# A change to a kernel

A Trainium2 kernel in raw Bass. Each change is traced through the code before it is run; then its result is given, and at the end why.

## The inputs

From the reference program:

~~~python
kernel_name = 'mk_vit_tower_d1_tok_img512_r4_a38f97'
~~~

The reference program's inputs, by name, type and shape:

~~~text
x: float32 [128, 64, 64, 3]
L0_tok_conv_w: float32 [16, 16, 15, 128]
L0_tok_conv_b: float32 [128]
L0_tok_gamma: float32 [128]
L0_tok_beta: float32 [128]
L0_tok_dense_w: float32 [128, 128]
L0_tok_dense_b: float32 [128]
L0_attn_wq: float32 [128, 128]
L0_attn_bq: float32 [128]
L0_attn_wk: float32 [128, 128]
L0_attn_bk: float32 [128]
L0_attn_wv: float32 [128, 128]
L0_attn_bv: float32 [128]
L0_attn_wg: float32 [128, 128]
L0_attn_bg: float32 [128]
L0_ffn_gate_w: float32 [64, 128]
L0_ffn_w1: float32 [64, 128, 64]
L0_ffn_w3: float32 [64, 128, 64]
L0_ffn_w2: float32 [64, 64, 128]
L0_ffn_sw1: float32 [128, 128]
L0_ffn_sw3: float32 [128, 128]
L0_ffn_sw2: float32 [128, 128]
~~~

## The kernel

This version passes the check below. Parts that the changes do not touch are left out, as marked.

~~~python
from contextlib import ExitStack
import numpy as np
import concourse.bass as bass
from concourse import mybir
F32 = mybir.dt.float32
BF16 = mybir.dt.bfloat16
I32 = mybir.dt.int32
U32 = mybir.dt.uint32
ALU = mybir.AluOpType
ACT = mybir.ActivationFunctionType
AX = mybir.AxisListType
P = 128
IMAGES, SIDE, CH = 128, 64, 3
PATCH = 16
GRID = SIDE // PATCH
T = GRID * GRID
TOKENS = IMAGES * T
NT = TOKENS // P
TG = 4
NG = NT // TG
GN = TG * P
TS = 2
NS = NT // TS
GB = IMAGES // NG
KP = PATCH * PATCH * CH
NCH = KP // P
NL = 3
HC = NCH // NL
EDGE = PATCH * CH
# ... lines 30 to 35 stand in the diff
HID = 64
BLK = 128
EG = 4
NEG = NE // EG
# ... lines 40 to 49 stand in the diff
    center = ident - np.float32(1.0 / P)
    gam = (1.0 - 2.0 ** (-5.0 - np.arange(HEADS, dtype=np.float32))).astype(np.float32)
    j, i = np.arange(P)[:, None], np.arange(P)[None, :]
    keep = (j // T == i // T) & (j >= i)
    decay = np.zeros((P, HEADS, P), np.float32)
# ... lines 55 to 57 left out
    before = (j < i).astype(np.float32)
    expert = np.broadcast_to(np.arange(NE, dtype=np.float32), (P, NE))
    left = np.broadcast_to(NE - np.arange(NE, dtype=np.float32), (P, NE))
# ... lines 61 to 63 left out
NC_CONST = 3 * P + 2 * NE + QM + HEADS * P
def tower(nc, xp, xe, wp, we, sq, w13, w2, vecs, rows, cst, out):
    ctx = ExitStack()
    with ctx:
        def sb(name, shape, dt=F32):
            return ctx.enter_context(nc.sbuf_tensor(name, shape, dt))
        def sem(name):
            return ctx.enter_context(nc.semaphore(name))
        buf = nc.dram_tensor("expert_rows", (ROWS, P), F32, kind="Internal").ap()
        C = sb("C", [P, NC_CONST])
        ident = C[:, 0:P]
        center = C[:, P:2 * P]
        before_f = C[:, 2 * P:3 * P]
        expert = C[:, 3 * P:3 * P + NE]
        left = C[:, 3 * P + NE:3 * P + 2 * NE]
        head = C[:, 3 * P + 2 * NE:3 * P + 2 * NE + QM]
        decay = C[:, 3 * P + 2 * NE + QM:NC_CONST]
        V = sb("V", [P, 5])
        conv_b, gamma, beta, bq, bk = (V[:, n:n + 1] for n in range(5))
        R = sb("R", [P, 3 * P])
        vg_bias, dense_bias = R[:, 0:2 * P], R[:, 2 * P:3 * P]
        SQ = sb("SQ", [P, 8 * P + NE])
        dw, wq, wk, wvg, s1, s3, s2, gw = (SQ[:, a:b] for a, b in (
# ... lines 87 to 90 left out
        WP = late_half[:, 0:NCH * 5 * P].rearrange("p (l s c d) -> p l s c d", l=NL, s=5, c=HC)
        W = sb("W", [P, NCH, P])
        WE = sb("WE", [2 * EDGE, 2, P])
        gdw = sb("gdw", [P, P])
        WD = sb("WD", [P, P])
        betab = sb("betab", [P, P])
        cvec = sb("cvec", [P, P])
# ... lines 98 to 104 stand in the diff
        X = sb("X", [P, 2, NCH, GN])
# ... lines 106 to 138 stand in the diff
        xb = sb("xb", [P, NW + 1, EG, P])
        w13o = sb("w13o", [P, EG, P])
        w2o = sb("w2o", [P, EG, P])
        xbT = sb("xbT", [P, 2, EG, BLK])
        gs = sb("gs", [P, 2, EG * BLK])
# ... lines 144 to 147 left out
        ovv = sb("ovv", [P, NE])
        ovw = sb("ovw", [P, NE])
# ... lines 150 to 152 left out
        ovexp = sb("ovexp", [P, NOV], I32)
        ovm = sb("ovm", [P, NOV])
        ova = sb("ova", [P, NOV])
        ovc = sb("ovc", [P, 8])
        ovs = sb("ovs", [P, 1])
# ... lines 158 to 164 stand in the diff
        Y = bank[4:6]
        SH1, SH3 = CONV[:, 0:TS * P], CONV[:, TS * P:2 * TS * P]
        c_in, decay_in, v_in, r_in, sq_in, we_in = (sem(n) for n in (
# ... lines 168 to 188 stand in the diff
        dve_step, pool_step = sem("dve_step"), sem("pool_step")
        count_ps, list_ready = sem("count_ps"), sem("list_ready")
        xb_in = [sem(f"xb_in{n}") for n in range(NW + 1)]
        w13_in, w2_in = [sem(f"w13_in{n}") for n in range(NWL)], [sem(f"w2_in{n}") for n in range(NWL)]
        ow_in = sem("ow_in")
        xbT_ps, xbT_ready, gu_ps, gs_ready, hT_ready, ey_ps, ys_ready = (sem(n) for n in (
            "xbT_ps", "xbT_ready", "gu_ps", "gs_ready", "hT_ready", "ey_ps", "ys_ready"))
        put, put_over, put_late = [sem(f"put{n}") for n in range(NY)], sem("put_over"), sem("put_late")
        sh_ps, shg_ready, shT_ready, so_ps, so_ready = (sem(n) for n in (
            "sh_ps", "shg_ready", "shT_ready", "so_ps", "so_ready"))
        pr_in = [sem(f"pr_in{n}") for n in range(NS)]
# ... lines 200 to 207 left out
        def run_before(g):
            return g + 1 if g < OVER else g + 2
# ... lines 210 to 216 stand in the diff
        def first_blocks(g):
            return buf[g * EG * CAP:(g + 1) * EG * CAP].rearrange("(e s) w -> s e w", e=EG)[0:BLK]
        @block.sync
        def _(sp):
            def load_group(g):
                if g >= 2:
                    sp.wait_ge(conv_ps, g - 1)
# ... lines 224 to 228 left out
                sp.dma_start(XE[:, g % 2], xe[g]).then_inc(x_in[g % 2][NL], 16)
            load_group(0)
            sp.dma_start(WE[:, :, :], we.rearrange("(c k) d -> k c d", k=2 * EDGE)).then_inc(we_in, 16)
            sp.dma_start(V[:, :], vecs).then_inc(v_in, 16)
            sp.dma_start(SQ[:, :], sq).then_inc(sq_in, 16)
            sp.dma_start(C[:, 0:NC_CONST - HEADS * P], cst[:, 0:NC_CONST - HEADS * P]).then_inc(c_in, 16)
            sp.dma_start(R[:, :], rows.partition_broadcast(P)).then_inc(r_in, 16)
# ... lines 236 to 243 stand in the diff
                sp.dma_start(main[:, n * FILLR:(n + 1) * FILLR], fill[:, :, :]).then_inc(filled, 16)
            load_group(3)
            for n in range(SPARES):
                sp.dma_start(spare[:, n * FILLR:(n + 1) * FILLR], fill[:, :, :]).then_inc(spare_filled, 16)
            def load_weights():
                for n in range(NWL):
                    c = slice(n * WEX, (n + 1) * WEX)
                    sp.dma_start(EW[:, 0, c], w13[c].rearrange("e d n -> d e n")).then_inc(w13_in[n], 16)
                sp.wait_ge(w_ready, NL)
# ... lines 253 to 304 left out
        def _(pe):
            def conv(g, j):
# ... lines 307 to 318 left out
                mm = nc.tensor.matmul(CONV[:, :], w, x, start=(j == 0), stop=(j == NCH + 1))
                if j == NCH + 1:
                    mm.then_inc(conv_ps, 1)
            def embed(t):
                pe.wait_ge(yT_ready, t // TG + 1)
                if t >= 1:
                    pe.wait_ge(h_ready, t)
# ... lines 326 to 391 stand in the diff
                    pe.wait_ge(so_ready, p)
                x = x2T[:, p * TS:(p + 1) * TS].rearrange("p t n -> p (t n)")
                nc.tensor.matmul(SH1, s1, x, start=True, stop=True)
                nc.tensor.matmul(SH3, s3, x, start=True, stop=True).then_inc(sh_ps, 1)
            def shared_down(p):
                pe.wait_ge(shT_ready, p + 1)
                for n in range(TS):
                    mm = nc.tensor.matmul(SH1[:, n * P:(n + 1) * P], shT[:, n], s2, start=True, stop=True)
# ... lines 400 to 406 left out
            nc.tensor.matmul(VG[:, 0:P], betab[:, :], dw, start=True, stop=True).then_inc(wd_ps, 1)
            pe.wait_ge(wd_ready, 1)
            pe.wait_ge(cvec_ready, 1)
            def conv_step(i, n):
                g, j = (i + 1) // TG + 1, 2 * ((i + 1) % TG) + n
                if i == 0:
                    conv(g, n)
                if g < NG:
# ... lines 415 to 441 stand in the diff
                if not first:
                    pe.wait_ge(xbT_ready, q - back + 1)
                for e in range(EG):
                    mm = nc.tensor.transpose(XT[u][:, e * BLK:(e + 1) * BLK], xb[:, v, e], ident)
                mm.then_inc(xbT_ps, 1)
            def gate_up(q, u, w, first=False, back=2):
# ... lines 448 to 450 left out
                for e in range(EG):
                    mm = nc.tensor.matmul(GU[u][:, e * BLK:(e + 1) * BLK], w[:, e], xbT[:, u, e],
                                          start=True, stop=True)
                mm.then_inc(gu_ps, 1)
            def down(q, u, w, first=False, back=2):
# ... lines 456 to 458 left out
                for e in range(EG):
                    mm = nc.tensor.matmul(Y[u][:, e * P:(e + 1) * P], hT[HID:P, u, e], w[HID:P, e],
# ... lines 461 to 496 left out
        def _(act):
            def evac_y(g):
                act.wait_ge(conv_ps, g + 1)
                if g == 0:
                    act.wait_ge(v_in, 16)
                if g >= 2:
                    act.wait_ge(y_ps, TG * (g - 1))
# ... lines 504 to 539 stand in the diff
                    act.wait_ge(shT_ready, p)
                nc.scalar.activation(shg[:, :], SH1, ACT.Silu).then_inc(shg_ready, 1)
            evac_y(0)
# ... lines 543 to 559 stand in the diff
                    act.wait_ge(gu_ps, q - back + 1)
                nc.scalar.activation(xbT[:, u].rearrange("p e s -> p (e s)"), XT[u][:, :], ACT.Copy
                                     ).then_inc(xbT_ready, 1)
            def gate(q, u, v=0, first=False, back=2):
# ... lines 564 to 566 left out
                nc.scalar.activation(gs[HID:P, u], GU[u][0:HID, :], ACT.Silu).then_inc(gs_ready, 1)
# ... lines 568 to 580 left out
        def _(dve):
            steps = [0]
            def own(ins):
                steps[0] += 1
                ins.then_inc(dve_step, 1)
                dve.wait_ge(dve_step, steps[0])
            for n in range(NL):
# ... lines 588 to 590 left out
                for s in range(2, 5):
                    ins = nc.vector.tensor_tensor(W[:, c], W[:, c], WP[:, n, s], ALU.add)
# ... lines 593 to 600 left out
            dve.wait_ge(c_in, 16)
            nc.vector.tensor_copy(before[:, :], before_f).then_inc(before_ready, 1)
            nc.vector.tensor_scalar(bqm[:, :], head, bq, None, ALU.mult).then_inc(bqm_ready, 1)
            dve.wait_ge(r_in, 16)
            dve.wait_ge(wd_ps, 1)
            nc.vector.tensor_tensor(cvec[:, :], VG[:, 0:P], dense_bias, ALU.add).then_inc(cvec_ready, 1)
            def step(ins):
# ... lines 608 to 720 stand in the diff
                    dve.wait_ge(so_ps, p)
                nc.vector.tensor_tensor(shT[:, :].rearrange("p t n -> p (t n)"), SH3, shg[:, :],
                                        ALU.mult).then_inc(shT_ready, 1)
            def shared_add(p):
                dve.wait_ge(so_ps, p + 1)
# ... lines 726 to 743 stand in the diff
                own(nc.vector.max(ovl[:, 8 * n:8 * n + 8], src[:, :]))
                if n < NOV // 8 - 1:
                    own(nc.vector.match_replace(dst[:, :], ovl[:, 8 * n:8 * n + 8], src[:, :], 0.0))
            own(nc.vector.tensor_scalar(ovf[:, :], ovl[:, :], -1.0, float(NE), ALU.mult, ALU.add))
            nc.vector.tensor_scalar(ovm[:, :], ovl[:, :], 0.5, None, ALU.is_gt)
            own(nc.vector.tensor_scalar(ova[:, :], expert[:, 0:NOV], -1.0, -float(BLK), ALU.add, ALU.mult))
            own(nc.vector.tensor_tensor(ovm[:, :], ovm[:, :], ova[:, :], ALU.mult))
            own(nc.vector.scalar_tensor_tensor(out=ovm[:, :], in0=expert[:, 0:NOV], scalar=float(BLK),
                                               in1=ovm[:, :], op0=ALU.mult, op1=ALU.add))
            nc.vector.scalar_tensor_tensor(out=ovrow[:, :], in0=ovf[:, :], scalar=float(CAP),
                                           in1=ovm[:, :], op0=ALU.mult, op1=ALU.add)
            nc.vector.tensor_scalar(ovexp[:, :], ovf[:, :], float(NE - 1), None, ALU.min)
# ... lines 756 to 761 stand in the diff
                    dve.wait_ge(ey_ps, q - back + 1)
                nc.vector.tensor_tensor(hT[HID:P, u].rearrange("p e s -> p (e s)"), GU[u][HID:P, :],
                                        gs[HID:P, u], ALU.mult).then_inc(hT_ready, 1)
# ... lines 765 to 787 left out
            for p in range(NS):
                dve.wait_ge(pr_in[p], 16 * TOPK * TS)
                dve.wait_ge(so_ready, p + 1)
                for k in range(TOPK):
                    for t in range(p * TS, (p + 1) * TS):
                        ins = nc.vector.scalar_tensor_tensor(out=h[:, t], in0=pr[:, t, k], scalar=pw[:, t, k:k + 1],
# ... lines 794 to 796 left out
                    if k < TOPK - 1:
                        dve.wait_ge(dve_step, last)
                ins.then_inc(fin_ready, 1)
        @block.gpsimd
        def _(pool):
            steps = [0]
            def own(ins):
# ... lines 804 to 819 stand in the diff
                    pool.wait_ge(pos_ps, t - 1)
# ... lines 821 to 853 stand in the diff
            more = pool.value_load(ovn[0:1, 0:1], min_val=0, max_val=NOV // EG - 1)
            for n in range(MORE):
                with pool.If(more > n):
                    pool.wait_ge(put_over, 16 * EG * (n + 2))
            pool.wait_ge(put_over, 16 * EG)
# ... lines 859 to 871 stand in the diff
    import concourse.bacc as bacc
    from concourse.bass_utils import run_bass_kernel_spmd
    x = np.asarray(x)
    img = x.reshape(NG, GB, GRID, PATCH, GRID, PATCH, CH).transpose(0, 3, 5, 6, 2, 4, 1)
# ... lines 876 to 897 left out
    rows = np.concatenate([np.asarray(L0_attn_bv), np.asarray(L0_attn_bg), np.asarray(L0_tok_dense_b)])
# ... lines 899 to 910 left out
~~~

## The check

Each version is built for the chip and then run in the instruction-level simulator with its race detector on. The run must end, and the outputs must be finite and agree with the reference within bounds. A version can fail by a data race, a semaphore race, a deadlock, NaN or inf, wrong values, a read of memory that it has not written, or a refusal by the build. The simulator fills memory that was never written with NaN and refuses most reads of bytes that still belong to an earlier tile. The race detector takes semaphore waits and drains, with what follows from them, as order. Queue order serves between TensorE's matmuls and transposes, except in the row-tile case below; on another engine it does not order a compute instruction's write after an earlier compute instruction's read, whatever the distance. It also counts as data races, when nothing orders them, two engines on one PSUM bank and 32-partition quadrant, reads included; two matmuls from different row tiles of one tiling mode into one bank and quadrant; and two Pool instructions in which different Q7 cores both read or both write the same 16 partitions, the cores being counted from each operand's start partition. A wait on an engine's compute instruction covers its earlier compute instructions. Most reads of SBUF or PSUM bytes last written under another tensor's name are refused, padding included.

## Change 1, to the kernel above

~~~diff
--- before.py
+++ after.py
@@ -30,6 +30,9 @@
 HEADS = 8
 HD = P // HEADS
 QM = 4
+BP = 32
+TB = 64
+NTB = P // TB
 NE = 64
 TOPK = 2
 CAP = 256
@@ -40,10 +43,12 @@
 NOV = 32
 NWL = 4
 WEX = NE // NWL
-BIG = 1 << 20
 LN_TOK, LN = 1e-3, 1e-5
 ROUTE_SCALE = 2.5
-ROWS = NE * CAP + NOV * BLK
+SLOTS = NE * CAP + NOV * BLK
+DROP = SLOTS
+ROWS = SLOTS + P
+assert NE * CAP + TOKENS * TOPK <= DROP and CAP % P == 0
 assert (TOKENS * TOPK) // (BLK + 1) < NOV
 def constants():
     ident = np.eye(P, dtype=np.float32)
@@ -98,7 +103,10 @@
         bqm = sb("bqm", [P, QM])
         before = sb("before", [P, P], BF16)
         ones = sb("ones", [P, P], BF16)
-        mhalf = sb("mhalf", [P, 1])
+        mhalf = sb("mhalf", [P, 3])
+        bvg = sb("bvg", [P, 2 * P], BF16)
+        bpart = sb("bpart", [P, 3, 2 * P], BF16)
+        brest = sb("brest", [P, 2, 2 * P])
         FILLR = 16
         fill = late_half[:, NCH * 5 * P:NCH * 5 * P + FILLR * P].rearrange("p (r d) -> p r d", r=FILLR)
         XR = 8
@@ -106,33 +114,31 @@
         XE = sb("XE", [2 * EDGE, 2, 2, GN])
         yT = sb("yT", [P, 2, GN])
         h = sb("h", [P, NT, P])
-        x2T = sb("x2T", [P, NT, P])
-        st1, st2, st3 = (sb(f"st{n}", [P, 2, 6]) for n in (1, 2, 3))
-        mv1, mv2, mv3 = (sb(f"mv{n}", [P, 2, 2]) for n in (1, 2, 3))
-        ve1, ve2, ve3 = (sb(f"ve{n}", [P, 2, 1]) for n in (1, 2, 3))
-        rs1, rs2, rs3 = (sb(f"rs{n}", [P, 2, 1]) for n in (1, 2, 3))
+        xT = sb("xT", [P, NT + 2, P])
+        x2T, xnT = xT[:, 0:NT], xT[:, NT:NT + 2]
+        EPS, VE = sb("EPS", [P, 3]), sb("VE", [P, 3])
+        stats = sb("stats", [P, 3, 6])
+        MV = sb("MV", [P, 2, 3, 2])
+        RS = sb("RS", [P, 2, 3])
         xn = sb("xn", [P, 2, P])
-        xnT = sb("xnT", [P, 2, P])
         qm = sb("qm", [P, 2, QM, P])
-        kT = sb("kT", [P, 2, 2, P])
+        kT = sb("kT", [P, 2, P])
         vg = sb("vg", [P, 4, 2 * P])
         ST = sb("ST", [P, 2, HEADS, P])
         go = sb("go", [P, P])
         xrow = sb("xrow", [P, XR, P])
         pw = sb("pw", [P, NT, TOPK])
         th = sb("th", [P, 2, NE])
-        sg = sb("sg", [P, NE])
-        top = sb("top", [P, 8])
-        topi = sb("topi", [P, 8], U32)
-        idx = sb("idx", [P, 4, TOPK])
+        top = sb("top", [P, NT, 8])
+        topi = sb("topi", [P, NT, 8], U32)
         OH = sb("OH", [P, 4, TOPK, NE], BF16)
         acc = sb("acc", [P, 3, NE], BF16)
-        ssum = sb("ssum", [P, 1])
-        srec = sb("srec", [P, 1])
+        ssum = sb("ssum", [P, NT, 1])
+        srec = sb("srec", [P, NT, 1])
         mpos = sb("mpos", [P, TOPK, NE])
         pos = sb("pos", [P, TOPK])
-        over = sb("over", [P, TOPK])
-        place = sb("place", [P, TOPK])
+        over = sb("over", [P, NT, TOPK])
+        limit = sb("limit", [P, TOPK])
         slots = sb("slots", [P, TOPK, NT], U32)
         NW = 6
         NY = 4
@@ -158,7 +164,9 @@
         ovn = sb("ovn", [P, 1], I32)
         pr = X[:, :, :, :].rearrange("p a c n -> p (a c n)")[:, 0:NT * TOPK * P].rearrange(
             "p (t k d) -> p t k d", t=NT, k=TOPK)
-        bank = [ctx.enter_context(nc.psum_tensor(f"bank{n}", [P, 512], F32)) for n in range(8)]
+        bank = [ctx.enter_context(nc.psum_tensor(f"bank{n}", [P, 512], F32)) for n in range(5)]
+        S = ctx.enter_context(nc.psum_tensor("scores", [P, 2, 512], F32))
+        bank += [S[:, 0], S[:, 1], ctx.enter_context(nc.psum_tensor("bank7", [P, 512], F32))]
         CONV, A, TR, QK, VG, S0, S1, O = bank
         XT = A, S1
         GU = bank[2:4]
@@ -168,21 +176,21 @@
             "c_in", "decay_in", "v_in", "r_in", "sq_in", "we_in"))
         wp_in = [sem(f"wp_in{n}") for n in range(NL)]
         x_in = [[sem(f"x_in{n}_{part}") for part in range(NL + 1)] for n in range(2)]
-        filled_tile, filled, pr_zeroed = sem("filled_tile"), sem("filled"), sem("pr_zeroed")
-        spare_filled = sem("spare_filled")
-        ones_set, kT_zeroed = sem("ones_set"), sem("kT_zeroed")
+        filled_tile, filled = sem("filled_tile"), sem("filled")
+        spare_filled, drop_filled = sem("spare_filled"), sem("drop_filled")
+        ones_set, ST_zeroed = sem("ones_set"), sem("ST_zeroed")
         w_ready, wd_in_ready, wd_ps, wd_ready, cvec_ready, bqm_ready, before_ready = (sem(n) for n in (
             "w_ready", "wd_in_ready", "wd_ps", "wd_ready", "cvec_ready", "bqm_ready", "before_ready"))
         conv_ps, yT_ready = sem("conv_ps"), sem("yT_ready")
-        y_ps, ystat, r1_ready, h_ready, hstat, r2_ready = (sem(n) for n in (
-            "y_ps", "ystat", "r1_ready", "h_ready", "hstat", "r2_ready"))
-        xn_ready, xnT_ps, xnT_ready = sem("xn_ready"), sem("xnT_ps"), sem("xnT_ready")
+        y_ps, ystat, h_ready, hstat, rs_ready, bvg_ready = (sem(n) for n in (
+            "y_ps", "ystat", "h_ready", "hstat", "rs_ready", "bvg_ready"))
+        xn_ready, turned, xT_ready = sem("xn_ready"), sem("turned"), sem("xT_ready")
         qk_ps, vg_ps, qk_ready, vg_ready, g_ready = (sem(n) for n in (
             "qk_ps", "vg_ps", "qk_ready", "vg_ready", "g_ready"))
-        s_ps, st_ready, av_ps, av_read, h2stat, r3_ready, h2_ready = (sem(n) for n in (
-            "s_ps", "st_ready", "av_ps", "av_read", "h2stat", "r3_ready", "h2_ready"))
-        xf_ready, x2T_ps, x2T_ready, lg_ps, th_ready, oh_ready = (sem(n) for n in (
-            "xf_ready", "x2T_ps", "x2T_ready", "lg_ps", "th_ready", "oh_ready"))
+        s_ps, st_ready, av_ps, av_read, h2stat, h2_ready = (sem(n) for n in (
+            "s_ps", "st_ready", "av_ps", "av_read", "h2stat", "h2_ready"))
+        xf_ready, lg_ps, th_ready, oh_ready = (sem(n) for n in (
+            "xf_ready", "lg_ps", "th_ready", "oh_ready"))
         acc_ready, pos_ps, pos_read, slot_ready = (sem(n) for n in (
             "acc_ready", "pos_ps", "pos_read", "slot_ready"))
         sent = [sem(f"sent{n}") for n in range(XR)]
@@ -210,7 +218,10 @@
         def stores(i):
             return len(range(i % NY, min(i, OVER), NY))
         MORE = NOV // EG - 1
-        LAST = NT + 5
+        LAST = NT + 4
+        FIRST2, LAST2 = 1, NT + 2
+        def turns(i):
+            return min(max(i - FIRST2 + 1, 0), LAST2 - FIRST2 + 1)
         FILLS = NE * CAP // P // FILLR
         SPARES = NOV * BLK // P // FILLR
         assert FILLS * FILLR * P == NE * CAP and SPARES * FILLR * P == NOV * BLK
@@ -236,8 +247,9 @@
             load_group(1)
             sp.dma_start(decay, cst[:, NC_CONST - HEADS * P:]).then_inc(decay_in, 16)
             sp.wait_ge(filled_tile, 1)
+            sp.dma_start(buf[SLOTS:ROWS], fill[:, 0]).then_inc(drop_filled, 16)
             main = buf[0:NE * CAP].rearrange("(p r) w -> p r w", p=P)
-            spare = buf[NE * CAP:].rearrange("(p r) w -> p r w", p=P)
+            spare = buf[NE * CAP:SLOTS].rearrange("(p r) w -> p r w", p=P)
             for n in range(FILLS):
                 if n == 3:
                     load_group(2)
@@ -326,66 +338,68 @@
                 y = yT[:, t // TG % 2, t % TG * P:(t % TG + 1) * P]
                 nc.tensor.transpose(A[:, 0:P], y, ident)
                 nc.tensor.matmul(A[:, P:2 * P], y, WD[:, :], start=True, stop=True).then_inc(y_ps, 1)
-            def turn_xn(t):
-                pe.wait_ge(xn_ready, t + 1)
-                if t >= 4:
-                    pe.wait_ge(x2T_ready, t - 3)
-                nc.tensor.transpose(TR[:, 0:P], xn[:, t % 2], ident).then_inc(xnT_ps, 1)
+            def turn(i):
+                a, f = 0 <= i - 1 < NT, 0 <= i - 3 < NT
+                if i > FIRST2:
+                    pe.wait_ge(xT_ready, turns(i - 1))
+                if i - 4 >= 0:
+                    pe.wait_ge(th_ready, i - 3)
+                if f:
+                    pe.wait_ge(xf_ready, i - 2)
+                    mm = nc.tensor.transpose(TR[:, 0:P], xrow[:, (i - 3) % XR], ident)
+                if a:
+                    pe.wait_ge(xn_ready, i)
+                    mm = nc.tensor.transpose(TR[:, P:2 * P], xn[:, (i - 1) % 2], ident)
+                mm.then_inc(turned, 1)
             def project(t):
-                pe.wait_ge(xnT_ready, t + 1)
+                pe.wait_ge(xT_ready, turns(t + 1))
                 if t >= 1:
                     pe.wait_ge(qk_ready, t)
                 nc.tensor.matmul(QK[:, 0:P], wq, xnT[:, t % 2], start=True, stop=True)
                 nc.tensor.matmul(QK[:, P:2 * P], wk, xnT[:, t % 2], start=True, stop=True).then_inc(qk_ps, 1)
                 if t >= 1:
                     pe.wait_ge(vg_ready, t)
-                nc.tensor.matmul(VG[:, 0:2 * P], xnT[:, t % 2], wvg, start=True, stop=True).then_inc(vg_ps, 1)
+                    pe.wait_ge(g_ready, t)
+                else:
+                    pe.wait_ge(bvg_ready, 1)
+                    pe.wait_ge(ones_set, 1)
+                nc.tensor.matmul(VG[:, 0:2 * P], xnT[:, t % 2], wvg, start=True, stop=False)
+                nc.tensor.matmul(VG[:, 0:2 * P], ones[0:3 * BP, :], bvg[0:3 * BP, :], start=False, stop=True
+                                 ).then_inc(vg_ps, 1)
             def scores(t):
                 pe.wait_ge(qk_ready, t + 1)
                 if t >= 1:
-                    pe.wait_ge(st_ready, 2 * t)
-                for n, s in enumerate((S0, S1)):
-                    mm = nc.tensor.matmul(s[:, :], kT[:, t % 2, n], qm[:, t % 2].rearrange("p a i -> p (a i)"),
-                                          start=True, stop=True)
+                    pe.wait_ge(st_ready, NTB * t)
+                for c in range(NTB):
+                    for n in range(2):
+                        rows, toks = slice(n * P // 2, (n + 1) * P // 2), slice(c * TB, (c + 1) * TB)
+                        mm = nc.tensor.matmul(S[toks, n, 0:QM * TB], kT[rows, t % 2, toks], qm[rows, t % 2, :, toks],
+                                              start=True, stop=True)
                 mm.then_inc(s_ps, 1)
-            def attend(t, n):
-                if n == 0:
-                    pe.wait_ge(vg_ready, t + 1)
-                    if t >= 2:
-                        pe.wait_ge(th_ready, t - 1)
-                pe.wait_ge(st_ready, 2 * t + n + 1)
-                for hh in range(n * QM, (n + 1) * QM):
+            def attend(t):
+                pe.wait_ge(vg_ready, t + 1)
+                pe.wait_ge(st_ready, NTB * (t + 1))
+                if t >= 2:
+                    pe.wait_ge(pos_read, t - 1)
+                for hh in range(HEADS):
                     mm = nc.tensor.matmul(O[:, hh * HD:(hh + 1) * HD], ST[:, t % 2, hh],
                                           vg[:, t % 4, hh * HD:(hh + 1) * HD], start=True, stop=True)
-                if n == 1:
-                    mm.then_inc(av_ps, 1)
+                mm.then_inc(av_ps, 1)
             def places(t):
                 pe.wait_ge(oh_ready, t + 1)
                 if t == 0:
                     pe.wait_ge(before_ready, 1)
                     pe.wait_ge(ones_set, 1)
-                if t >= 1:
-                    pe.wait_ge(acc_ready, t)
-                pe.wait_ge(av_read, min(t + 3, NT))
-                pe.wait_ge(th_ready, t + 1)
+                pe.wait_ge(acc_ready, t + 1)
+                pe.wait_ge(av_read, min(t + 2, NT))
                 for k in range(TOPK):
-                    mm = nc.tensor.matmul(O[:, 0:NE], before[:, :], OH[:, t % 4, k],
-                                          start=(k == 0), stop=(t == 0 and k == TOPK - 1))
-                if t >= 1:
-                    mm = nc.tensor.matmul(O[:, 0:NE], ones[:, :], acc[:, t % 3], start=False, stop=True)
-                mm.then_inc(pos_ps, 1)
-            def turn_xf(t):
-                pe.wait_ge(xf_ready, t + 1)
-                pe.wait_ge(xnT_ready, min(t + 4, NT))
-                nc.tensor.transpose(TR[:, 0:P], xrow[:, t % XR], ident).then_inc(x2T_ps, 1)
+                    nc.tensor.matmul(O[:, 0:NE], before[:, :], OH[:, t % 4, k], start=(k == 0), stop=False)
+                nc.tensor.matmul(O[:, 0:NE], ones[:, :], acc[:, t % 3], start=False, stop=True).then_inc(pos_ps, 1)
             def logits(t):
-                pe.wait_ge(x2T_ready, t + 1)
-                if t >= 1:
-                    pe.wait_ge(pos_read, t)
-                pe.wait_ge(av_read, min(t + 2, NT))
-                nc.tensor.matmul(O[:, 0:NE], x2T[:, t], gw, start=True, stop=True).then_inc(lg_ps, 1)
+                pe.wait_ge(xT_ready, turns(t + 3))
+                nc.tensor.matmul(TR[:, 0:NE], x2T[:, t], gw, start=True, stop=True).then_inc(lg_ps, 1)
             def shared_up(p):
-                pe.wait_ge(x2T_ready, TS * (p + 1))
+                pe.wait_ge(xT_ready, turns(TS * (p + 1) + 2))
                 if p == 0:
                     pe.wait_ge(yT_ready, NG)
                 else:
@@ -415,27 +429,23 @@
                     conv(g, j)
             embed(0)
             for i in range(LAST):
+                if 0 <= i - 3 < NT:
+                    attend(i - 3)
+                conv_step(i, 0)
+                if 0 <= i - 4 < NT:
+                    places(i - 4)
                 if 0 <= i - 2 < NT:
                     scores(i - 2)
-                if 0 <= i - 4 < NT:
-                    turn_xf(i - 4)
-                if 0 <= i - 3 < NT:
-                    attend(i - 3, 0)
+                conv_step(i, 1)
+                if FIRST2 <= i <= LAST2:
+                    turn(i)
+                if i + 1 < NT:
+                    embed(i + 1)
                 if 0 <= i - 1 < NT:
                     project(i - 1)
                 if 0 <= i - 3 < NT:
-                    attend(i - 3, 1)
-                conv_step(i, 0)
-                if i < NT:
-                    turn_xn(i)
-                if 0 <= i - 5 < NT:
-                    places(i - 5)
-                if i + 1 < NT:
-                    embed(i + 1)
-                conv_step(i, 1)
-                if 0 <= i - 4 < NT:
-                    logits(i - 4)
-            pe.wait_ge(acc_ready, NT)
+                    logits(i - 3)
+            pe.wait_ge(acc_ready, NT + 1)
             pe.wait_ge(pos_read, NT)
             nc.tensor.matmul(O[:, 0:NE], ones[:, :], acc[:, NT % 3], start=True, stop=True).then_inc(count_ps, 1)
             def turn_rows(q, u, v=0, first=False, back=2):
@@ -504,36 +514,41 @@
                 nc.scalar.activation(yT[:, g % 2].rearrange("d (b p) -> d b p", p=T),
                                      CONV[:, :].rearrange("d (p b) -> d b p", p=T),
                                      ACT.Identity, bias=conv_b).then_inc(yT_ready, 1)
-            def evac_xn(t):
-                act.wait_ge(xnT_ps, t + 1)
-                if t >= 2:
-                    act.wait_ge(vg_ps, t - 1)
-                nc.scalar.activation(xnT[:, t % 2], TR[:, 0:P], ACT.Copy).then_inc(xnT_ready, 1)
+            def evac_turned(i):
+                act.wait_ge(turned, turns(i))
+                a, f = 0 <= i - 1 < NT, 0 <= i - 3 < NT
+                if a and i - 3 >= 0:
+                    act.wait_ge(vg_ps, i - 2)
+                if a and f:
+                    first, second = i - 3, NT + (i - 1) % 2
+                    out, src = xT[:, first:second + 1:second - first], TR[:, 0:2 * P].rearrange("p (k n) -> p k n", k=2)
+                elif a:
+                    out, src = xnT[:, (i - 1) % 2], TR[:, P:2 * P]
+                else:
+                    out, src = x2T[:, i - 3], TR[:, 0:P]
+                nc.scalar.activation(out, src, ACT.Copy).then_inc(xT_ready, 1)
             def evac_qk(t):
                 act.wait_ge(qk_ps, t + 1)
                 if t == 0:
                     act.wait_ge(bqm_ready, 1)
-                    act.wait_ge(kT_zeroed, 1)
                 if t >= 2:
                     act.wait_ge(s_ps, t - 1)
                 for m in range(QM):
                     nc.scalar.activation(qm[:, t % 2, m], QK[:, 0:P], ACT.Identity,
                                          bias=bqm[:, m:m + 1], scale=head[:, m:m + 1])
-                for n in range(2):
-                    own = slice(n * P // 2, (n + 1) * P // 2)
-                    ins = nc.scalar.activation(kT[own, t % 2, n], QK[own, P:2 * P], ACT.Identity, bias=bk[own])
-                ins.then_inc(qk_ready, 1)
-            def gates(t):
-                act.wait_ge(vg_ready, t + 1)
-                nc.scalar.activation(vg[:, t % 4, P:2 * P], vg[:, t % 4, P:2 * P], ACT.Silu).then_inc(g_ready, 1)
-            def evac_xf(t):
-                act.wait_ge(x2T_ps, t + 1)
-                nc.scalar.activation(x2T[:, t], TR[:, 0:P], ACT.Copy).then_inc(x2T_ready, 1)
+                nc.scalar.activation(kT[:, t % 2], QK[:, P:2 * P], ACT.Identity, bias=bk).then_inc(qk_ready, 1)
+            def evac_vg(t):
+                act.wait_ge(vg_ps, t + 1)
+                if t >= 4:
+                    act.wait_ge(av_ps, t - 3)
+                    act.wait_ge(av_read, t - 3)
+                nc.scalar.activation(vg[:, t % 4, 0:P], VG[:, 0:P], ACT.Copy).then_inc(vg_ready, 1)
+                nc.scalar.activation(vg[:, t % 4, P:2 * P], VG[:, P:2 * P], ACT.Silu).then_inc(g_ready, 1)
             def tanhs(t):
                 act.wait_ge(lg_ps, t + 1)
                 if t >= 2:
                     act.wait_ge(oh_ready, t - 1)
-                nc.scalar.activation(th[:, t % 2], O[:, 0:NE], ACT.Tanh, scale=0.5).then_inc(th_ready, 1)
+                nc.scalar.activation(th[:, t % 2], TR[:, 0:NE], ACT.Tanh, scale=0.5).then_inc(th_ready, 1)
             def shared_gate(p):
                 act.wait_ge(sh_ps, p + 1)
                 if p >= 1:
@@ -543,17 +558,15 @@
             act.wait_ge(wd_ps, 1)
             nc.scalar.activation(WD[:, :], QK[:, 0:P], ACT.Copy).then_inc(wd_ready, 1)
             for i in range(LAST):
-                if 0 <= i - 4 < NT:
-                    evac_xf(i - 4)
-                if 0 <= i - 1 < NT:
-                    evac_qk(i - 1)
-                    gates(i - 1)
-                if i < NT:
-                    evac_xn(i)
+                if 0 <= i - 2 < NT:
+                    evac_qk(i - 2)
+                    evac_vg(i - 2)
                 if i % TG == 2 and i // TG + 1 < NG:
                     evac_y(i // TG + 1)
-                if 0 <= i - 4 < NT:
-                    tanhs(i - 4)
+                if FIRST2 <= i <= LAST2:
+                    evac_turned(i)
+                if 0 <= i - 3 < NT:
+                    tanhs(i - 3)
             def evac_rows(q, u, v=0, first=False, back=2):
                 act.wait_ge(xbT_ps, q + 1)
                 if not first:
@@ -608,113 +621,75 @@
                 steps[0] += 1
                 ins.then_inc(dve_step, 1)
                 return steps[0]
-            def head_steps(i):
-                y, c = i < NT, 0 <= i - 5 < NT
-                t, u = i, i - 5
-                if y:
-                    dve.wait_ge(y_ps, t + 1)
-                    y1 = step(nc.vector.bn_stats(st1[:, t % 2], A[:, 0:P]))
-                if c:
-                    dve.wait_ge(th_ready, u + 1)
-                    c1 = step(nc.vector.tensor_scalar(sg[:, :], th[:, u % 2], 0.5, 0.5, ALU.mult, ALU.add))
-                if y:
-                    dve.wait_ge(dve_step, y1)
-                    nc.vector.bn_aggr(mv1[:, t % 2], st1[:, t % 2]).then_inc(ystat, 1)
-                if c:
-                    dve.wait_ge(dve_step, c1)
-                    c2 = step(nc.vector.max(top[:, :], sg[:, :]))
-                    dve.wait_ge(dve_step, c2)
-                    c3 = step(nc.vector.max_index(topi[:, :], top[:, :], sg[:, :]))
-                    c6 = step(nc.vector.tensor_scalar(ssum[:, :], top[:, 0:1], top[:, 1:2], 1e-20,
-                                                      ALU.add, ALU.add))
-                    dve.wait_ge(dve_step, c3)
-                    c4 = step(nc.vector.tensor_copy(idx[:, u % 4], topi[:, 0:TOPK]))
-                    dve.wait_ge(dve_step, c6)
-                    c7 = step(nc.vector.reciprocal(srec[:, :], ssum[:, :]))
-                    if u >= 4:
-                        dve.wait_ge(pos_ps, u - 3)
-                        dve.wait_ge(acc_ready, u - 3)
-                    dve.wait_ge(dve_step, c4)
-                    nc.vector.tensor_tensor(OH[:, u % 4], expert.unsqueeze(1).broadcast_to([P, TOPK, NE]),
-                                            idx[:, u % 4].unsqueeze(2).broadcast_to([P, TOPK, NE]),
-                                            ALU.is_equal).then_inc(oh_ready, 1)
-                    dve.wait_ge(dve_step, c7)
-                    nc.vector.tensor_scalar(pw[:, u], top[:, 0:TOPK], srec[:, 0:1], ROUTE_SCALE,
-                                            ALU.mult, ALU.mult)
-                if y:
-                    dve.wait_ge(r1_ready, t + 1)
-                    if t == 0:
-                        dve.wait_ge(cvec_ready, 1)
-                    nc.vector.scalar_tensor_tensor(out=h[:, t], in0=A[:, P:2 * P], scalar=rs1[:, t % 2],
-                                                   in1=cvec[:, :], op0=ALU.mult, op1=ALU.add).then_inc(h_ready, 1)
-                if y:
-                    dve.wait_ge(h_ready, t + 1)
-                    h2 = step(nc.vector.bn_stats(st2[:, t % 2], h[:, t]))
-                if y:
-                    dve.wait_ge(dve_step, h2)
-                    nc.vector.bn_aggr(mv2[:, t % 2], st2[:, t % 2]).then_inc(hstat, 1)
-            def middle_steps(i):
-                a, f = 0 <= i - 3 < NT, 0 <= i - 5 < NT
-                t, u = i - 3, i - 5
-                if a:
-                    dve.wait_ge(av_ps, t + 1)
-                    dve.wait_ge(g_ready, t + 1)
-                    nc.vector.tensor_tensor(go[:, :], O[:, 0:P], vg[:, t % 4, P:2 * P], ALU.mult
-                                            ).then_inc(av_read, 1)
-                if a:
-                    dve.wait_ge(av_read, t + 1)
-                    nc.vector.tensor_tensor(h[:, t], h[:, t], go[:, :], ALU.add).then_inc(h2_ready, 1)
-                if f:
-                    dve.wait_ge(pos_ps, u + 1)
-                    nc.vector.tensor_tensor(mpos[:, :, :], O[:, 0:NE].unsqueeze(1).broadcast_to([P, TOPK, NE]),
-                                            OH[:, u % 4], ALU.mult).then_inc(pos_read, 1)
-                if f:
-                    dve.wait_ge(pos_read, u + 1)
-                    f2 = step(nc.vector.tensor_reduce(pos[:, :], mpos[:, :, :], AX.X, ALU.add))
-                if a:
-                    dve.wait_ge(h2_ready, t + 1)
-                    a3 = step(nc.vector.bn_stats(st3[:, t % 2], h[:, t]))
-                if f:
-                    dve.wait_ge(dve_step, f2)
-                    step(nc.vector.tensor_scalar(over[:, :], pos[:, :], CAP - 0.5, float(BIG),
-                                                 ALU.is_gt, ALU.mult))
-                    f4 = step(nc.vector.scalar_tensor_tensor(out=place[:, :], in0=idx[:, u % 4],
-                                                             scalar=float(CAP), in1=pos[:, :],
-                                                             op0=ALU.mult, op1=ALU.add))
-                if a:
-                    dve.wait_ge(dve_step, a3)
-                    nc.vector.bn_aggr(mv3[:, t % 2], st3[:, t % 2]).then_inc(h2stat, 1)
-                if f:
-                    dve.wait_ge(dve_step, f4)
-                    nc.vector.tensor_tensor(slots[:, :, u], over[:, :], place[:, :], ALU.add).then_inc(slot_ready, 1)
-            def bias_vg(t):
-                dve.wait_ge(vg_ps, t + 1)
+            def y_stats(t):
+                dve.wait_ge(y_ps, t + 1)
+                s = step(nc.vector.bn_stats(stats[:, 0], A[:, 0:P]))
+                dve.wait_ge(dve_step, s)
+                nc.vector.bn_aggr(MV[:, t % 2, 0], stats[:, 0]).then_inc(ystat, 1)
+            def choose(t):
+                dve.wait_ge(th_ready, t + 1)
+                s = step(nc.vector.max(top[:, t], th[:, t % 2]))
+                dve.wait_ge(dve_step, s)
+                s = step(nc.vector.max_index(topi[:, t], top[:, t], th[:, t % 2]))
                 if t >= 4:
-                    dve.wait_ge(av_ps, t - 3)
-                nc.vector.tensor_tensor(vg[:, t % 4], VG[:, 0:2 * P], vg_bias, ALU.add).then_inc(vg_ready, 1)
-            def norm_h(t):
-                dve.wait_ge(r2_ready, t + 1)
+                    dve.wait_ge(pos_ps, t - 3)
+                    dve.wait_ge(acc_ready, t - 2)
+                dve.wait_ge(dve_step, s)
+                nc.vector.tensor_tensor(OH[:, t % 4], expert.unsqueeze(1).broadcast_to([P, TOPK, NE]),
+                                        topi[:, t, 0:TOPK].unsqueeze(2).broadcast_to([P, TOPK, NE]),
+                                        ALU.is_equal).then_inc(oh_ready, 1)
+            def attended(t):
+                dve.wait_ge(av_ps, t + 1)
+                dve.wait_ge(g_ready, t + 1)
+                nc.vector.tensor_tensor(go[:, :], O[:, 0:P], vg[:, t % 4, P:2 * P], ALU.mult).then_inc(av_read, 1)
+                dve.wait_ge(av_read, t + 1)
+                dve.wait_ge(xn_ready, t + 1)
+                nc.vector.tensor_tensor(h[:, t], h[:, t], go[:, :], ALU.add).then_inc(h2_ready, 1)
+                dve.wait_ge(h2_ready, t + 1)
+                s = step(nc.vector.bn_stats(stats[:, 2], h[:, t]))
                 if t >= 2:
-                    dve.wait_ge(xnT_ps, t - 1)
-                nc.vector.tensor_scalar(xn[:, t % 2], h[:, t], mv2[:, t % 2, 0:1], rs2[:, t % 2],
-                                        ALU.subtract, ALU.mult).then_inc(xn_ready, 1)
-            def norm_h2(t):
-                dve.wait_ge(r3_ready, t + 1)
-                if t >= XR:
-                    dve.wait_ge(sent[t % XR], 16 * TOPK * (t // XR))
-                    dve.wait_ge(x2T_ps, t - XR + 1)
-                nc.vector.tensor_scalar(xrow[:, t % XR], h[:, t], mv3[:, t % 2, 0:1], rs3[:, t % 2],
-                                        ALU.subtract, ALU.mult).then_inc(xf_ready, 1)
+                    dve.wait_ge(xf_ready, t - 1)
+                dve.wait_ge(dve_step, s)
+                nc.vector.bn_aggr(MV[:, (t + 3) % 2, 2], stats[:, 2]).then_inc(h2stat, 1)
+            def place(t):
+                s = step(nc.vector.tensor_scalar(limit[:, :], topi[:, t, 0:TOPK], float(CAP), CAP - 0.5,
+                                                 ALU.mult, ALU.add))
+                dve.wait_ge(pos_ps, t + 1)
+                nc.vector.tensor_tensor(mpos[:, :, :], O[:, 0:NE].unsqueeze(1).broadcast_to([P, TOPK, NE]),
+                                        OH[:, t % 4], ALU.mult).then_inc(pos_read, 1)
+                dve.wait_ge(pos_read, t + 1)
+                s = step(nc.vector.tensor_reduce(pos[:, :], mpos[:, :, :], AX.X, ALU.add))
+                dve.wait_ge(dve_step, s)
+                s = step(nc.vector.tensor_tensor(over[:, t], pos[:, :], limit[:, :], ALU.is_gt))
+                dve.wait_ge(dve_step, s)
+                nc.vector.scalar_tensor_tensor(out=slots[:, :, t], in0=over[:, t], scalar=float(DROP), in1=pos[:, :],
+                                               op0=ALU.mult, op1=ALU.max).then_inc(slot_ready, 1)
+            def embedded(t):
+                dve.wait_ge(rs_ready, t + 1)
+                if t == 0:
+                    dve.wait_ge(cvec_ready, 1)
+                nc.vector.scalar_tensor_tensor(out=h[:, t], in0=A[:, P:2 * P], scalar=RS[:, t % 2, 0:1],
+                                               in1=cvec[:, :], op0=ALU.mult, op1=ALU.add).then_inc(h_ready, 1)
+                dve.wait_ge(h_ready, t + 1)
+                s = step(nc.vector.bn_stats(stats[:, 1], h[:, t]))
+                if t >= 2:
+                    dve.wait_ge(xn_ready, t - 1)
+                dve.wait_ge(dve_step, s)
+                nc.vector.bn_aggr(MV[:, (t + 1) % 2, 1], stats[:, 1]).then_inc(hstat, 1)
             def decay_scores(t):
                 dve.wait_ge(s_ps, t + 1)
                 if t == 0:
                     dve.wait_ge(decay_in, 16)
+                    dve.wait_ge(ST_zeroed, 1)
                 if t >= 2:
                     dve.wait_ge(av_ps, t - 1)
-                for n, s in enumerate((S0, S1)):
+                for c in range(NTB):
+                    toks = slice(c * TB, (c + 1) * TB)
                     nc.vector.tensor_tensor(
-                        ST[:, t % 2, n * QM:(n + 1) * QM].rearrange("p a i -> p (a i)"), s[:, :],
-                        decay[:, n * 512:(n + 1) * 512], ALU.mult).then_inc(st_ready, 1)
+                        ST[toks, t % 2, :, toks].rearrange("p (n m) i -> p n m i", m=QM),
+                        S[toks, :, 0:QM * TB].rearrange("p n (m i) -> p n m i", m=QM),
+                        decay[toks].rearrange("p (n m i) -> p n m i", n=2, m=QM)[:, :, :, toks],
+                        ALU.mult).then_inc(st_ready, 1)
             def shared_hidden(p):
                 dve.wait_ge(shg_ready, p + 1)
                 if p >= 1:
@@ -726,18 +701,22 @@
                 hp = h[:, p * TS:(p + 1) * TS].rearrange("p t n -> p (t n)")
                 nc.vector.tensor_tensor(hp, SH1, hp, ALU.add).then_inc(so_ready, 1)
             for i in range(LAST):
-                head_steps(i)
+                if i < NT:
+                    y_stats(i)
+                if 0 <= i - 4 < NT:
+                    choose(i - 4)
+                if 0 <= i - 3 < NT:
+                    attended(i - 3)
+                if 0 <= i - 4 < NT:
+                    place(i - 4)
+                if i < NT:
+                    embedded(i)
                 if 0 <= i - 2 < NT:
                     decay_scores(i - 2)
-                if i < NT:
-                    norm_h(i)
-                if 0 <= i - 1 < NT:
-                    bias_vg(i - 1)
-                middle_steps(i)
-                if 0 <= i - 3 < NT:
-                    norm_h2(i - 3)
             dve.wait_ge(count_ps, 1)
-            own(nc.vector.scalar_tensor_tensor(out=ovv[:, :], in0=O[:, 0:NE], scalar=BLK + 0.5, in1=left,
+            own(nc.vector.scalar_tensor_tensor(out=ovw[:, :], in0=expert, scalar=-float(CAP), in1=O[:, 0:NE],
+                                               op0=ALU.mult, op1=ALU.add))
+            own(nc.vector.scalar_tensor_tensor(out=ovv[:, :], in0=ovw[:, :], scalar=BLK + 0.5, in1=left,
                                                op0=ALU.is_gt, op1=ALU.mult))
             for n in range(NOV // 8):
                 src, dst = (ovv, ovw) if n % 2 == 0 else (ovw, ovv)
@@ -756,6 +735,16 @@
             own(nc.vector.tensor_scalar(ovc[:, :], ovl[:, ::EG], 0.5, None, ALU.is_gt))
             own(nc.vector.tensor_reduce(ovs[:, :], ovc[:, 1:], AX.X, ALU.add))
             nc.vector.tensor_copy(ovn[:, :], ovs[:, :]).then_inc(list_ready, 1)
+            chosen = top[:, :, 0:TOPK]
+            own(nc.vector.tensor_scalar(chosen, chosen, 0.5, 0.5, ALU.mult, ALU.add))
+            own(nc.vector.scalar_tensor_tensor(out=ssum[:, :, :], in0=top[:, :, 0:1], scalar=1e-20,
+                                               in1=top[:, :, 1:2], op0=ALU.add, op1=ALU.add))
+            own(nc.vector.reciprocal(srec[:, :, :], ssum[:, :, :]))
+            own(nc.vector.scalar_tensor_tensor(out=pw[:, :, :], in0=chosen, scalar=ROUTE_SCALE,
+                                               in1=srec[:, :, :].broadcast_to([P, NT, TOPK]),
+                                               op0=ALU.mult, op1=ALU.mult))
+            own(nc.vector.scalar_tensor_tensor(out=pw[:, :, :], in0=over[:, :, :], scalar=0.5, in1=pw[:, :, :],
+                                               op0=ALU.is_lt, op1=ALU.mult))
             def hidden(q, u, v=0, first=False, back=2):
                 dve.wait_ge(gs_ready, q + 1)
                 if not first:
@@ -804,16 +793,51 @@
                 steps[0] += 1
                 ins.then_inc(pool_step, 1)
                 pool.wait_ge(pool_step, steps[0])
-            pool.memset(kT[:, :, :, :], 0.0).then_inc(kT_zeroed, 1)
             pool.memset(fill[:, :, :], 0.0).then_inc(filled_tile, 1)
+            pool.memset(ST[:, :, :, :], 0.0).then_inc(ST_zeroed, 1)
             pool.memset(mhalf[:, :], -0.5)
-            pool.memset(acc[:, 0], 0.0)
+            pool.memset(MV[:, :, :, :], 1.0)
+            pool.memset(EPS[:, 0:1], LN_TOK)
+            pool.memset(EPS[:, 1:3], LN)
             own(pool.memset(ones[:, :], 1.0))
             pool.sem_inc(ones_set, 1)
-            def rstd(t, stat, eps, mv, ve, rs, ready):
-                pool.wait_ge(stat, t + 1)
-                own(pool.tensor_scalar(ve[:, t % 2], mv[:, t % 2, 1:2], 1.0, eps, ALU.mult, ALU.add))
-                pool.tensor_tensor(rs[:, t % 2], ve[:, t % 2], mhalf[:, :], ALU.pow).then_inc(ready, 1)
+            pool.wait_ge(c_in, 16)
+            pool.tensor_scalar(acc[:, 0], expert, CAP / P, None, ALU.mult).then_inc(acc_ready, 1)
+            pool.memset(bvg[:, :], 0.0)
+            pool.wait_ge(r_in, 16)
+            own(pool.tensor_copy(bpart[:, 0], vg_bias))
+            own(pool.tensor_tensor(brest[:, 0], vg_bias, bpart[:, 0], ALU.subtract))
+            own(pool.tensor_copy(bpart[:, 1], brest[:, 0]))
+            own(pool.tensor_tensor(brest[:, 1], brest[:, 0], bpart[:, 1], ALU.subtract))
+            own(pool.tensor_copy(bpart[:, 2], brest[:, 1]))
+            for n in range(3):
+                own(pool.tensor_copy(bvg[n * BP:n * BP + 1], bpart[n * BP:n * BP + 1, n]))
+            pool.sem_inc(bvg_ready, 1)
+            def rstd(i):
+                if i < NT:
+                    pool.wait_ge(ystat, i + 1)
+                if 0 <= i - 1 < NT:
+                    pool.wait_ge(hstat, i)
+                if 0 <= i - 3 < NT:
+                    pool.wait_ge(h2stat, i - 2)
+                if 2 <= i < NT + 2:
+                    pool.wait_ge(h_ready, i - 1)
+                own(pool.tensor_tensor(VE[:, :], MV[:, i % 2, :, 1], EPS[:, :], ALU.add))
+                own(pool.tensor_tensor(RS[:, i % 2], VE[:, :], mhalf[:, :], ALU.pow))
+                pool.sem_inc(rs_ready, 1)
+            def norm_h(t):
+                if t >= 2:
+                    pool.wait_ge(turned, turns(t - 1))
+                b = (t + 1) % 2
+                pool.tensor_scalar(xn[:, t % 2], h[:, t], MV[:, b, 1, 0:1], RS[:, b, 1:2],
+                                   ALU.subtract, ALU.mult).then_inc(xn_ready, 1)
+            def norm_h2(t):
+                if t >= XR:
+                    pool.wait_ge(sent[t % XR], 16 * TOPK * (t // XR))
+                    pool.wait_ge(turned, turns(t - XR + 3))
+                b = (t + 3) % 2
+                pool.tensor_scalar(xrow[:, t % XR], h[:, t], MV[:, b, 2, 0:1], RS[:, b, 2:3],
+                                   ALU.subtract, ALU.mult).then_inc(xf_ready, 1)
             def accumulate(t):
                 pool.wait_ge(oh_ready, t + 1)
                 if t >= 2:
@@ -821,33 +845,28 @@
                 own(pool.tensor_tensor(acc[:, (t + 1) % 3], acc[:, t % 3], OH[:, t % 4, 0], ALU.add))
                 pool.tensor_tensor(acc[:, (t + 1) % 3], acc[:, (t + 1) % 3], OH[:, t % 4, 1], ALU.add
                                    ).then_inc(acc_ready, 1)
-                pool.wait_ge(acc_ready, t + 1)
+                pool.wait_ge(acc_ready, t + 2)
             def send(t, k):
                 pool.wait_ge(slot_ready, t + 1)
                 pool.wait_ge(xf_ready, t + 1)
                 if t == 0:
                     pool.wait_ge(filled, 16 * FILLS)
+                    pool.wait_ge(drop_filled, 16)
                 pool.indirect_dma_start(
                     buf, bass.IndirectOffsetOnAxis(ap=slots[:, k, t:t + 1], axis=0),
-                    xrow[:, t % XR], None, bounds_check=NE * CAP - 1, oob_is_err=False
-                ).then_inc(sent[t % XR], 16)
+                    xrow[:, t % XR], None).then_inc(sent[t % XR], 16)
             for i in range(LAST):
-                if i < NT:
-                    rstd(i, ystat, LN_TOK, mv1, ve1, rs1, r1_ready)
-                if 0 <= i - 6 < NT:
-                    send(i - 6, 0)
-                if 0 <= i - 5 < NT:
-                    accumulate(i - 5)
-                if i < NT:
-                    rstd(i, hstat, LN, mv2, ve2, rs2, r2_ready)
-                if 0 <= i - 6 < NT:
-                    send(i - 6, 1)
+                if 0 <= i - 4 < NT:
+                    accumulate(i - 4)
+                if i <= LAST2:
+                    rstd(i)
                 if 0 <= i - 3 < NT:
-                    rstd(i - 3, h2stat, LN, mv3, ve3, rs3, r3_ready)
-            for k in range(TOPK):
-                send(NT - 1, k)
-            pool.wait_ge(conv_ps, NG)
-            pool.memset(pr[:, :, :, :], 0.0).then_inc(pr_zeroed, 1)
+                    norm_h2(i - 3)
+                if 0 <= i - 1 < NT:
+                    norm_h(i - 1)
+                if 0 <= i - 4 < NT:
+                    for k in range(TOPK):
+                        send(i - 4, k)
             for q in range(OVER):
                 pool.wait_ge(ys_ready, q + 1)
                 pool.dma_start(first_blocks(group(q)), ys[:, q % NY]).then_inc(put[q % NY], 16)
@@ -859,13 +878,12 @@
             pool.wait_ge(put_late, 16 * (NB - 1 - OVER))
             for z in range(NY):
                 pool.wait_ge(put[z], 16 * stores(NY * NB + z))
-            pool.wait_ge(pr_zeroed, 1)
+            pool.wait_ge(conv_ps, NG)
             for t in range(NT):
                 for k in range(TOPK):
                     pool.indirect_dma_start(
                         pr[:, t, k], None, buf,
-                        bass.IndirectOffsetOnAxis(ap=slots[:, k, t:t + 1], axis=0),
-                        bounds_check=NE * CAP - 1, oob_is_err=False).then_inc(pr_in[t // TS], 16)
+                        bass.IndirectOffsetOnAxis(ap=slots[:, k, t:t + 1], axis=0)).then_inc(pr_in[t // TS], 16)
 def kernel(x, L0_tok_conv_w, L0_tok_conv_b, L0_tok_gamma, L0_tok_beta, L0_tok_dense_w, L0_tok_dense_b,
            L0_attn_wq, L0_attn_bq, L0_attn_wk, L0_attn_bk, L0_attn_wv, L0_attn_bv, L0_attn_wg, L0_attn_bg,
            L0_ffn_gate_w, L0_ffn_w1, L0_ffn_w3, L0_ffn_w2, L0_ffn_sw1, L0_ffn_sw3, L0_ffn_sw2):
~~~

### Trace

1. The diff, hunk by hunk.
- Constants: BP=32, TB=64, NTB=2; 128 drop rows from row 20480; BIG removed.
- SBUF: `mhalf` widened; `bvg`, `bpart`, `brest`, joined `xT`, `EPS`, `VE`, `stats`, `MV`, `RS` new; `kT` halved; per-token `top`, `topi`, `over`.
- PSUM: banks 5 and 6 become one tensor `S`.
- Semaphores: `rs_ready`, `turned`, `xT_ready`, `bvg_ready`, `ST_zeroed`, `drop_filled` replace older ones.
- SP: fills the drop rows.
- PE: joint `turn`, bias by a second matmul, 64-token score blocks, `logits` moved to TR, new order.
- ACT: `evac_turned`, `evac_vg`, simpler `evac_qk`.
- DVE: `y_stats`, `choose`, `attended`, `place`, `embedded`, block decay, routing weights at the end.
- Pool: new memsets, bias split, joint `rstd`, both normalisations, unbounded sends and gathers.

2. Sizes. NT=16, NG=4, LAST=20 and LAST2=18. `turn` runs for i=1..18, 18 times, and `turns(18)`=18. The last `x2T`, token 15, is turned at i=18; `place(15)` runs at i=19. The counts agree. The full SBUF total cannot be formed from the printed lines.

3. Are the score matmuls legal and free of a bank conflict? For c=0, n=0 the operands are kT rows 0:64, output S[0:64, bank 5]; n=1 uses rows 64:128 and bank 6. Row tile 0 writes only bank 5 and row tile 64 only bank 6. Both operands start at the same partition, with N=4*64=256. PE waits `st_ready >= 2*t`, the two DVE reads of the previous token. This closes. DVE then reads both banks and fills only diagonal 64-token blocks of ST; the off-diagonal ones are zero from Pool, behind `dve.wait_ge(ST_zeroed, 1)`.

4. TR sharing. At i=3, `turn` waits xT_ready 2, then xf_ready 1 and xn_ready 3. `evac_turned(3)` writes xT[0] and xT[16], step 16. At i=16 the pair is 13 and 17, step 4. `logits(i-3)` waits `turns(i)`, so ACT has finished reading. The next `turn` waits `th_ready, i-3`, the tanh of token i-4. Closed. xnT reuse: at i=3 ACT waits vg_ps 1, so project(0) is done.

5. Bank O. `attend(t)` follows `pos_read, t-1`, the read for token t-2, whose `places` was the last use. `places(t)` waits av_read t+2, and DVE runs `attended` before `place` in the same round. At i=5: attend(2), then places(1) waits av_read 3, which is attended(2). No cycle.

6. Could the larger loop deadlock? At i=0, PE embed(0), DVE bn_aggr, Pool rstd(0), DVE h, then PE embed(1). At i=5, rstd(5) needs ystat 6, hstat 5 and h2stat 3, all issued by DVE before it waits for rs_ready 6. PE's turn needs norm_h2(2) and norm_h(4), which come after rstd(5). At i=18 rstd needs only h2stat 16. It drains.

7. Routing numbers. acc[0]=2*expert; the ones matmul sums 128 of them to 256*expert. With counts, bf16 values reach 126+32=158, exact integers. `limit` is expert*256+255.5; an overflow takes max(20480, pos), and pos is at most 63*256+4096=20224. The row lies inside ROWS, and the drop rows are written behind `drop_filled`. `pw` is zeroed by `is_lt`. `ovw` subtracts 256*expert again before the count test. Values agree.

8. Bias in VG. bvg is zero except rows 0, 32, 64, which hold three bf16 parts; ones[0:96] sums them. Every copy goes through Pool's `own`, so its wait covers the earlier memset although the Q7 cores differ. PE waits bvg_ready and ones_set. ACT's two reads are covered by vg_ready and g_ready before VG is rewritten. Closed.

9. MV rotation. Round i reads MV[i%2]; kind 1 writes (t+1)%2 and kind 2 writes (t+3)%2, matching. Reuse of kind 0 follows rs_ready of the previous round; kind 1 waits xn_ready t-1; kind 2 waits xf_ready t-1. RS reuse waits h_ready i-1. The steady state closes.

10. First writes of MV. Pool issues `pool.memset(MV[:, :, :, :], 1.0)` after the `fill` and `ST` memsets. DVE at i=0 issues `nc.vector.bn_aggr(MV[:, t % 2, 0], stats[:, 0])`, writing MV[:,0,0]. What orders the two writes? DVE waits y_ps 1 and its own dve_step. y_ps 1 comes from embed(0), which waits yT_ready 1; ACT's evac_y(0) waits conv_ps 1 and v_in. The printed preamble waits are c_in, r_in, wd_ps, wd_ready, cvec_ready: DMA, PE, ACT and DVE only.

11. Could a Pool semaphore come in sideways? `filled_tile` is raised by the fill memset, issued before MV's; SP also loads groups 0 and 1 before waiting on it. `ST_zeroed` also precedes the MV memset, and DVE meets it only at i=2. `ones_set` would cover MV, but its printed waits are in project(0) and places(0), both after embed(0). `rs_ready` is waited for in embedded(0), after the bn_aggr. The reverse wait, Pool on ystat, comes after the memset on Pool and says nothing about when DVE started. The Trainium skill's overview states that engines run in parallel and synchronise only through semaphores. Some setup lines on DVE and PE are left out; none printed closes this.

12. Does the old code excuse it? Formerly mv1..mv3 were written by DVE alone; the memset is a new second writer. In time the memset most likely lands far earlier, so values would be right, yet nothing orders the writes. The same applies to MV[:,1,1] in embedded(0), except that rs_ready 1 covers it there, since it follows Pool's `own` waits. The bare overlap is thus MV[:,0,0] at t=0.

13. Weighing. Bank rows, counts, slot numbers and loop order close. The remaining fault is a write-after-write between Pool's memset and DVE's first bn_aggr, present on every schedule as an unordered pair. The forecast is a data race, with doubt only from the left-out setup lines.

Verdict before the run: it fails with a data race (chance of passing: 27 in 100).

### Result

The version failed with a data race.

~~~text
RaceCondition: Single-core race (core 0)
WRITE(MV) without proper synchronization with prior op WRITE(MV) which is Pool instruction #8, but this WRITE is only synchronized with Pool instructions through #4.
Prior Instruction I-4569 :  PL Memset out=[dt.float32@MV_set:[[12, 128], [1, 12]]] mode=Const constant=1065353216 
Current Instruction I-3560 : DVE BNStatsAggregate wait:S[dve_step]>=10 out=[dt.float32@MV_set:[[12, 128], [1, 2]]] in=[dt.float32@stats_set:[[18, 128], [1, 6]]]  update:S[ystat]++1
~~~

## Trying a fix

Step 10 names it: the prior op, Pool instruction #8, is the MV memset of 1.0 (1065353216); the current one is DVE's first `bn_aggr`, ordered with Pool only through #4. DVE needs a wait behind that memset; `ones_set`, raised after Pool's `own` wait, supplies it.

~~~diff
--- before.py
+++ after.py
@@ -623,4 +623,6 @@
                 return steps[0]
             def y_stats(t):
+                if t == 0:
+                    dve.wait_ge(ones_set, 1)
                 dve.wait_ge(y_ps, t + 1)
                 s = step(nc.vector.bn_stats(stats[:, 0], A[:, 0:P]))
~~~

`ones_set` follows a Pool wait that covers the MV memset, so every later DVE write of MV is ordered after it. Pool raises it before its first cross-engine wait, so no cycle arises, and its count stays 1. The other MV reuses are covered by `rs_ready`, `xn_ready` and `xf_ready`. What remains is a second fault that this early stop hid, in the left-out lines or in the unbounded sends and gathers. Chance of passing: 76 in 100.

The patched version passed the check.

The run confirms that the added wait removes the reported race and that no second fault shows in the simulator; the patched version was not run on a chip. It is a cure: the first DVE write of `MV` now follows the memset. The wait stands ahead of `bn_stats`, which does not touch `MV`, so that instruction's overlap with the Pool memsets up to `ones` is given up. The change itself stays whole.

## Why change 1 failed

The rule is the check's: two engines' writes to the same bytes need semaphore order, and a wait puts a write after another engine's write only if it stands ahead of the later one and covers the earlier one. Before the change DVE was the only printed writer of `mv1`, `mv2` and `mv3`. A late memset on a chip would replace the mean and variance with 1.0, giving a wrong `RS`; how likely that timing is was not measured.

The trace in hindsight. The forecast before the run was right, by the real cause. Steps 10 and 11 decided it. Step 7 overstates a number: "bf16 values reach 126+32=158". Each of 16 tokens on a partition adds at most one to an expert if its two choices differ, so the largest is 63·2+16 = 142; both are exact in bf16. Step 11 left open the omitted setup lines; the message settles that they do not order DVE's write after the memset.

To carry over. When a change adds a start-up memset on one engine to a buffer that another engine writes, look for a wait ahead of the other engine's first write that covers the memset, directly or through other engines; a wait that comes after that write does not order it.
